# A change to a kernel

A Trainium2 kernel in raw Bass for eight cores. Each change is traced through the code before it is run; then its result is given, and at the end why.

## The inputs

The reference program's inputs, by name, type and shape, before any split over the cores:

~~~text
x: float32 [8, 512, 512]
condB_theta: float32 [8]
condB_phi: float32 [8]
itok_B_34_63: int32 [8]
fside_Bx16xSxS_0: float32 [8, 16, 512, 512]
itok_B_0_15: int32 [8]
condB_dt: float32 [8]
mask_Bx1xSxS_bk0: bool [8, 1, 512, 512]
L1_cond_W_ada: float32 [512, 1024]
L1_cond_b_ada: float32 [1024]
L1_cond_Wq: float32 [512, 512]
L1_cond_bq: float32 [512]
L1_cond_Wk: float32 [512, 512]
L1_cond_bk: float32 [512]
L1_cond_Wv: float32 [512, 512]
L1_cond_bv: float32 [512]
L1_cond_Wo: float32 [512, 512]
L1_cond_bo: float32 [512]
L1_cond_W1: float32 [512, 2048]
L1_cond_b1: float32 [2048]
L1_cond_W2: float32 [2048, 512]
L1_cond_b2: float32 [512]
L1_cond_g2: float32 [512]
L1_cond_beta2: float32 [512]
L2_cond_down_W: float32 [128, 512]
L2_cond_down_b: float32 [128]
L2_cond_up_W: float32 [512, 128]
L2_cond_up_b: float32 [512]
L2_cond_expert_W: float32 [16, 128, 128]
L2_cond_expert_b: float32 [16, 128]
L2_cond_domain_emb: float32 [16, 128]
L2_cond_ln_gamma: float32 [512]
L2_cond_ln_beta: float32 [512]
L3_cond_A_grid: float32 [2, 512, 512]
L3_cond_B_grid: float32 [3, 512, 512]
~~~

## The kernel

This version passes the check below. Parts that the changes do not touch are left out, as marked.

~~~python
import math
from contextlib import ExitStack
import concourse.bass as bass
import concourse.mybir as mybir
from concourse.alu_op_type import AluOpType as ALU
ACT = mybir.ActivationFunctionType
F32 = mybir.dt.float32
F32R = mybir.dt.float32r
BF16 = mybir.dt.bfloat16
I32 = mybir.dt.int32
U8 = mybir.dt.uint8
P = 128
S = 512
D = 512
T = S // P
DT = D // P
HEADS = 16
DH = D // HEADS
GH = P // DH
GROUPS = HEADS // GH
STEPS = GROUPS * T
UNITS = STEPS * GH
# ... lines 23 to 25 left out
FQ = FT // QUARTERS
# ... lines 27 to 38 left out
COL_BK = COL_BQ + GROUPS
COL_DOWN_B = COL_BK + GROUPS
# ... lines 41 to 47 left out
ROW_BV, ROW_BO, ROW_G2, ROW_BETA2 = range(4)
# ... lines 49 to 54 left out
EDGE_ROWS = 2 * LAST
ORDER = (0, LAST, 1, 2)
ENDS = (1, 2, LAST, 0)
JOB_X, JOB_Q0, JOB_K0 = 0, T, T + 1
JOB_V = T + 4
JOB_QK = JOB_V + T
OUTPUT_GROUPS = [range(GROUPS // 2), range(GROUPS // 2, GROUPS - 1), range(GROUPS - 1, GROUPS)]
EARLY_STAGES = len(OUTPUT_GROUPS) - 1
# ... lines 63 to 74 stand in the diff
    if g == 1:
        return range(which - 1, which)
    first = g * T * GH - 23 + 7 * which
    return range(first, first + 4)
def slot_taken(g, which):
    return slot_project(g, which)[-1] + 1
def slot_oa(stage, j):
    if stage == 0:
        return slot_taken(GROUPS - 1, 1) + 1 + (len(OUTPUT_GROUPS[0]) + 1) * j + j // 3
    return (OUTPUT_GROUPS[stage][-1] + 1) * T * GH + 2 + GH * j
# ... lines 85 to 91 stand in the diff
    return JOB_QK + 2 * (g - 2) if g >= 2 else JOB_Q0 + 2 * g
def job_k(g):
    return job_q(g) + 1
def by_rows(array):
# ... lines 96 to 102 left out
def three(hi_lo_left, hi_lo_right):
    return [(hi_lo_left[i], hi_lo_right[j]) for i, j in HI_LO]
class Shared:
    def __init__(self, nc, ctx):
        def sb(name, shape, dt=F32):
            return ctx.enter_context(nc.sbuf_tensor(name, shape, dt))
        def sem(name):
            return ctx.enter_context(nc.semaphore(name))
# ... lines 111 to 125 left out
        self.banks = [ctx.enter_context(nc.psum_tensor(f"shared{i}", [P, 512], F32)) for i in range(SCORE_BANKS)]
    def slot(self, n, part, tiles=DT):
        size = DT * D
        return self.weights[:, n, part * size:(part + 1) * size].rearrange("p (t n) -> p t n", t=tiles)
# ... lines 130 to 132 left out
def attention(nc, a, shared, h):
    with ExitStack() as ctx:
        def sb(name, shape, dt=F32, at=ctx):
            return at.enter_context(nc.sbuf_tensor("at_" + name, shape, dt))
        def sem(name):
            return ctx.enter_context(nc.semaphore("at_" + name))
        def bank(name):
            return ctx.enter_context(nc.psum_tensor("at_" + name, [P, 512], F32))
        ident, x1, raw = shared.ident, shared.x1, shared.raw
# ... lines 142 to 164 stand in the diff
        minus_mean, offset = sb("minus_mean", [P, T]), sb("offset", [P, T])
        angle, turns, waves = (sb(n, [P, 2, 4]) for n in ("angle", "turns", "waves"))
# ... lines 167 to 180 stand in the diff
        neg_max, sums, spoilt, recip = ([sb(f"{n}{i}", [P, GH]) for i in range(2)]
                                        for n in ("neg_max", "sums", "spoilt", "recip"))
# ... lines 183 to 192 stand in the diff
        norm_rows_in = sem("norm_rows_in")
        ada_in = [sem(f"ada_in{i}") for i in range(DT)]
        raw_in = [sem(f"raw_in{i}") for i in range(3)]
        x_in, mask_landed = [sem(f"x_in{i}") for i in range(2)], sem("mask_landed")
        bias_landed = [sem(f"bias_landed{i}") for i in range(SLOTS)]
# ... lines 198 to 200 left out
        stats_made, rstd_chain, rstd_made, x_ready = sem("stats_made"), sem("rstd_chain"), sem("rstd_made"), sem("x_ready")
        residual_made, residual_chain, residual_scaled = sem("residual_made"), sem("residual_chain"), sem("residual_scaled")
        means_negated, offset_made = sem("means_negated"), sem("offset_made")
        unshifted_made, values_rounded = sem("unshifted_made"), sem("values_rounded")
# ... lines 205 to 225 stand in the diff
        def load_bias(engine, s):
            g, t, slot = s // T, s % T, s % SLOTS
            engine.dma_start(probs[:, slot * GH:(slot + 1) * GH, :],
                             bias_tiles[g * GH:(g + 1) * GH, t].rearrange("h p k -> p h k")).then_inc(bias_landed[slot], 16)
        def bias_seen(engine, s):
            engine.wait_ge(bias_landed[s % SLOTS], 16 * (s // SLOTS + 1))
        def job_bank(n):
# ... lines 233 to 263 stand in the diff
                sp.dma_start(shared.columns[:, :], a["columns"]).then_inc(trig_in, 16)
                sp.dma_start(ada_row[:, :], a["L1_cond_b_ada"].rearrange("(o n) -> o n", o=1)).then_inc(row_in, 16)
                for i in range(2):
                    sp.dma_start(x1[:, i * HX:(i + 1) * HX, :], by_rows(a["x"])[:, i * HX:(i + 1) * HX, :]).then_inc(x_in[i], 16)
# ... lines 268 to 272 left out
                sp.dma_start(raw_q, by_tiles("L1_cond_Wq")).then_inc(raw_in[0], 16)
                sp.dma_start(mask_in[:, :, :], by_rows(a["mask"])).then_inc(mask_landed, 16)
                sp.dma_start(raw_v, by_tiles("L1_cond_Wv")).then_inc(raw_in[2], 16)
                def load_w1(q):
# ... lines 277 to 303 stand in the diff
            def _(pool):
                g_ = nc.gpsimd
                identity(nc, pool, shared.padded, ident, zeroed).then_inc(shared.ident_made, 1)
                g_.memset(shared.power[:, :], -0.5).then_inc(shared.ident_made, 1)
                g_.memset(shared.eps[:, :], EPS).then_inc(shared.ident_made, 1)
                def inverse_deviation(n):
                    t = n % T
                    pool.wait_ge(stats_made, 2 * n + 2)
                    g_.tensor_tensor(rstd[:, t:t + 1], moments[:, t, 1:2], shared.eps[:, :], ALU.add).then_inc(rstd_chain, 1)
                    pool.wait_ge(rstd_chain, n + 1)
                    g_.tensor_tensor(rstd[:, t:t + 1], rstd[:, t:t + 1], shared.power[:, :], ALU.pow).then_inc(rstd_made, 1)
                def masked(u):
# ... lines 316 to 318 left out
                    g_.tensor_tensor(tile, tile, masked_add[:, s % T, :], ALU.add).then_inc(bias_masked, 1)
# ... lines 320 to 330 left out
                for t in range(T):
                    pool.wait_ge(residual_scaled, t + 1)
                    g_.tensor_tensor(x1[:, t, :], x1[:, t, :], bo, ALU.add).then_inc(residual_made, 1)
                pool.wait_ge(mask_made, 1)
                for u in ON_POOL:
# ... lines 336 to 342 left out
            def _(dve):
# ... lines 344 to 359 left out
                for c in range(2):
                    then(v.tensor_scalar(turns[:, c, :], angle[:, c, :], 1 / (2 * math.pi), 0.25 * c, ALU.mult, ALU.add))
                then(v.tensor_scalar(turns[:, :, :], turns[:, :, :], ROUND, None, ALU.add))
                then(v.tensor_scalar(turns[:, :, :], turns[:, :, :], ROUND, None, ALU.subtract))
                for part in (TWO_PI_A, TWO_PI_B, TWO_PI_C):
                    then(v.scalar_tensor_tensor(angle[:, :, :], turns[:, :, :], -part, angle[:, :, :], ALU.mult, ALU.add))
                then(v.tensor_scalar(angle[:, 1, :], angle[:, 1, :], math.pi / 2, None, ALU.add))
                v.tensor_scalar(angle[:, :, :], angle[:, :, :], PI_IN, -PI_IN, ALU.min, ALU.max).then_inc(waved, 1)
                then(v.tensor_scalar(bq[:, :], bq_raw, DH ** -0.5, None, ALU.mult))
                dve.wait_ge(row_in, 16)
                v.tensor_scalar(ada_row[:, 0:D], ada_row[:, 0:D], 1.0, None, ALU.add).then_inc(ones_made, 1)
                dve.wait_ge(shared.ident_made, 3)
                v.tensor_copy(ident_bf[:, :], ident[:, :]).then_inc(consts, 1)
                def rotate(i):
                    half = slice(i * HX, (i + 1) * HX)
                    for c in range(2):
# ... lines 376 to 378 left out
                        v.scalar_tensor_tensor(first, first, cos, rot[:, 0, c, half, :], ALU.mult, ALU.add).then_inc(rotated, 1)
# ... lines 380 to 392 left out
                def take_columns():
                    for c, row in enumerate((scale_row, shift_row)):
                        dve.wait_ge(cond_made, c + 1)
                        v.tensor_tensor(diagonal[:, c, :, :], row[:, :].rearrange("p (n t) -> p t n", t=DT),
                                        ident[:, :].rearrange("p (o n) -> p o n", o=1).to_broadcast([P, DT, P]), ALU.mult).then_inc(cond_chain, 1)
                    for c in range(2):
                        dve.wait_ge(cond_chain, c + 1)
                        v.tensor_reduce(cond_cols[:, c * DT:(c + 1) * DT], diagonal[:, c, :, :],
                                        mybir.AxisListType.X, ALU.add).then_inc(cond_taken, 1)
                    dve.wait_ge(cond_taken, 2)
                def in_order(row):
                    return row.rearrange("p (f c) -> p f c", c=4)
                def scale_residual(t):
                    if t == 0:
                        dve.wait_ge(job_taken, JOB_X + DT)
# ... lines 408 to 410 left out
                    v.tensor_tensor(x1[:, t, :], unshifted[:, t, :], shift_row[:, :], ALU.add).then_inc(residual_scaled, 1)
                def take_rest(job, nth, lo, hi, bias=None):
                    dve.wait_ge(rounded, nth)
                    source = in_shape(job_bank(job), lo)
                    if bias is None:
                        v.tensor_tensor(lo, source, hi.bitcast(F32), ALU.subtract).then_inc(hid_taken if job in JOB_H else job_taken, 1)
                    else:
                        v.scalar_tensor_tensor(lo, source, bias, hi.bitcast(F32), ALU.add, ALU.subtract).then_inc(job_taken, 1)
                def rest_q(g):
                    take_rest(job_q(g), T + 2 * g + 1, q_parts(g)[1], q_parts(g)[0], bq[:, g:g + 1])
                def rest_k(g):
                    take_rest(job_k(g), T + 2 * g + 2, k_parts(g)[1], k_parts(g)[0], bk[:, g:g + 1])
                def columns_of(part, j):
                    return part[:, :, j * P:(j + 1) * P]
                take_columns()
                for t in range(DT):
# ... lines 427 to 430 left out
                    v.tensor_scalar(xt[1][:, t, :], unshifted[:, t, :], cond_cols[:, DT + t:DT + t + 1], None, ALU.add).then_inc(job_taken, 1)
                dve.wait_ge(weights_rounded, QUERIES_ROUNDED)
                v.scalar_tensor_tensor(wq[1], raw_q, DH ** -0.5, wq[0].bitcast(F32), ALU.mult, ALU.subtract).then_inc(queries_split, 1)
# ... lines 434 to 437 left out
                def take_v(t):
                    if t == 0:
                        dve.wait_ge(rows_in, 16)
                    dve.wait_ge(job_filled, JOB_V + t + 1)
# ... lines 442 to 454 stand in the diff
                    dve.wait_ge(probs_turned, u + 1)
                    if s >= 2:
                        dve.wait_ge(ctx_ready, s - 1)
                    v.tensor_copy(probs_t[s % 2][:, head, :, :].rearrange("p t k -> p (t k)"),
                                  ps_p[u % 2][:, :]).then_inc(turned_taken[u % 2], 1)
                def spoil(s):
                    dve.wait_ge(scores_biased, GH * (s + 1))
                    v.tensor_scalar(spoilt[s % 2][:, :], neg_max[s % 2][:, :], 1.0e10, 0.0, ALU.mult, ALU.mult).then_inc(recip_made, 1)
                def invert(s):
                    dve.wait_ge(probs_ready, GH * (s + 1))
# ... lines 465 to 467 left out
                def join_spoilt(s):
                    dve.wait_ge(recip_made, 2 * s + 2)
                    v.tensor_tensor(recip[s % 2][:, :], recip[s % 2][:, :], spoilt[s % 2][:, :], ALU.add).then_inc(recip_ready, 1)
                def take_ctx(s):
                    g, t = s // T, s % T
                    dve.wait_ge(recip_copied, s + 1)
                    v.tensor_tensor(ctx_t[:, g, t * P:(t + 1) * P], ps_ctx[s % 2], recip_b[s % 2][:, :],
                                    ALU.mult).then_inc(ctx_taken, 1)
                def round_w1(q, t):
                    if t == 0:
                        last = (JOB_V + T - 1, job_q(GROUPS - 1), job_k(GROUPS - 1), job_k(GROUPS - 1))[q]
# ... lines 479 to 481 left out
                def new_x1_a(stage, j):
# ... lines 483 to 485 left out
                    else:
                        dve.wait_ge(job_taken, n - T + 1)
                    dve.wait_ge(job_filled, n + 1)
                    v.tensor_tensor(x1[:, j, :], job_bank(n)[:, :], x1[:, j, :], ALU.add).then_inc(job_taken, 1)
                def new_x1(j):
                    dve.wait_ge(job_taken, JOB_OA + T * (EARLY_STAGES - 1) + j + 1)
                    dve.wait_ge(job_filled, JOB_O[j] + 1)
                    v.tensor_tensor(x1[:, j, :], job_bank(JOB_O[j])[:, :], x1[:, j, :], ALU.add).then_inc(job_taken, 1)
                    dve.wait_ge(job_taken, JOB_O[j] + 1)
# ... lines 495 to 497 left out
                def scale_normal(j):
                    dve.wait_ge(stats_made, 2 * (T + j) + 2)
                    if j == 0:
                        dve.wait_ge(norm_rows_in, 16)
                        dve.wait_ge(probs_turned, UNITS)
                    v.scalar_tensor_tensor(normed[j], x1[:, j, :], moments[:, j, 0:1], g2,
                                           ALU.subtract, ALU.mult).then_inc(hid_scaled, 1)
                def rest_h(j):
                    take_rest(JOB_H[j], T + 2 * GROUPS + j + 1, columns_of(h[1], j), columns_of(h[0], j))
                last_steps = UNITS + TAKE + 2
                for t in range(last_steps):
                    if t < UNITS:
# ... lines 510 to 513 left out
                    if 0 <= t - TAKE < UNITS and (t - TAKE) % GH in DVE_HEADS:
                        take_turned(t - TAKE)
                    step = t // GH - 1
                    if t % GH == 0 and 1 <= step <= STEPS:
                        join_spoilt(step - 1)
                    if t % GH == 0 and 0 <= step < STEPS:
                        spoil(step)
                    if t % GH == GH - 1 and 0 <= step < STEPS:
                        invert(step)
                    for g in range(1, GROUPS):
# ... lines 524 to 529 left out
                    if t >= TAKE_CTX and (t - TAKE_CTX) % GH == 0 and (t - TAKE_CTX) // GH < STEPS:
                        take_ctx((t - TAKE_CTX) // GH)
                    for q, at in enumerate(W1_AT):
                        if 0 <= t - at - 1 < DT and q not in W1_ON_POOL:
                            rest_w1(dve, nc.vector, q, [t - at - 1])
                        if 0 <= t - at < DT:
                            round_w1(q, t - at)
# ... lines 537 to 540 left out
                    for j in range(T - 1):
                        if t == slot_o(j) + 1 and t < UNITS + 2:
# ... lines 543 to 545 left out
                take_ctx(STEPS - 1)
# ... lines 547 to 554 left out
            def _(act):
                def round_job(job, out, bias=0.0):
                    if job in JOB_H:
                        act.wait_ge(hid_filled, JOB_H.index(job) + 1)
                    else:
                        act.wait_ge(job_filled, job + 1)
                    source = in_shape(job_bank(job), out)
# ... lines 562 to 572 stand in the diff
                    act.wait_ge(scores_biased, u + 1)
                    tile = probs[:, u % RING, :]
                    nc.scalar.activation(tile, tile, ACT.Exp, scale=-1.0, bias=neg_max[s % 2][:, head:head + 1],
                                         accum_out=sums[s % 2][:, head:head + 1]).then_inc(probs_ready, 1)
                def take_turned(u):
                    s, head = u // GH, u % GH
                    act.wait_ge(probs_turned, u + 1)
                    if s >= 2:
                        act.wait_ge(ctx_ready, s - 1)
                    nc.scalar.copy(probs_t[s % 2][:, head, :, :].rearrange("p t k -> p (t k)"),
                                   ps_p[u % 2][:, :]).then_inc(turned_taken[u % 2], 1)
                def copy_recip(s):
                    act.wait_ge(recip_spread, s + 1)
                    if s >= 2:
                        act.wait_ge(ctx_taken, s - 1)
                    nc.scalar.copy(recip_b[s % 2][:, :], ps_recip[s % 2]).then_inc(recip_copied, 1)
# ... lines 589 to 592 left out
                def turn_x(i):
                    half = slice(i * HX, (i + 1) * HX)
# ... lines 595 to 618 left out
                round_weights(raw_in[0], raw_q, wq, DH ** -0.5)
                act.wait_ge(mask_landed, 16)
                nc.scalar.activation(masked_add[:, :, :], mask_in[:, :, :], ACT.Identity, scale=MASKED).then_inc(mask_made, 1)
# ... lines 622 to 625 left out
                for t in range(UNITS + TAKE):
                    for g in range(1, GROUPS):
                        if t == slot_taken(g, 0):
                            round_q(g)
                        if t == slot_taken(g, 1):
                            round_k(g)
                    if 0 <= t - TAKE < UNITS and (t - TAKE) % GH not in DVE_HEADS:
# ... lines 633 to 640 stand in the diff
                    if t >= CONTEXT and (t - CONTEXT) % GH == 0:
                        copy_recip((t - CONTEXT) // GH)
                for s in range((UNITS + TAKE - CONTEXT - 1) // GH + 1, STEPS - 1):
                    copy_recip(s)
                def make_divisor(j):
                    act.wait_ge(rstd_made, T + j + 1)
                    if j == 0:
                        act.wait_ge(probs_turned, UNITS)
                    nc.scalar.activation(divisors[j], ident[:, :], ACT.Identity, scale=rstd[:, j:j + 1]).then_inc(divisor_made, 1)
                make_divisor(0)
                copy_recip(STEPS - 1)
                for j in range(1, T):
                    make_divisor(j)
                    round_job(JOB_H[j - 1], h[0][:, :, (j - 1) * P:j * P])
                nc.scalar.activation(unused[:, :], shared.power[:, :], ACT.Gelu_apprx_sigmoid)
                round_job(JOB_H[LAST], h[0][:, :, LAST * P:])
            @block.tensor
            def _(pe):
                def bank_free(n):
                    before = [k for k in range(n) if job_bank(k) is job_bank(n)]
                    if before:
# ... lines 662 to 669 stand in the diff
                        bank_free(n)
                    for k in range(first, last):
                        lhs, rhs = products[k]
                        product = nc.tensor.matmul(job_bank(n)[:, :], lhs, rhs, start=(k == 0), stop=(k == len(products) - 1))
                    if last == len(products):
                        product.then_inc(job_filled, 1)
                def project(which, g, first=0, last=None):
                    w, cols = (wq, wk)[which], slice(g * P, (g + 1) * P)
                    job((job_q, job_k)[which](g), [(w[i][:, t, cols], xt[j][:, t, :]) for i, j in HI_LO for t in range(DT)],
                        first, last)
                def values(t):
                    cols = slice(t * P, (t + 1) * P)
                    job(JOB_V + t, [(xt[i][:, k, cols], wv[j][:, k, :]) for i, j in HI_LO for k in range(DT)])
                def turn_tile(n, source):
                    bank_free(n)
# ... lines 685 to 716 stand in the diff
                        pe.wait_ge(residual_scaled, T)
                    if u >= 2:
                        pe.wait_ge(turned_taken[u % 2], u // 2)
                    for t in range(T):
                        last = nc.tensor.transpose(ps_p[u % 2][:, t * P:(t + 1) * P],
                                                   probs[:, u % RING, t * P:(t + 1) * P], ident[:, :])
                    last.then_inc(probs_turned, 1)
                def context(s):
                    g = s // T
                    if s < 2:
# ... lines 727 to 734 stand in the diff
                            last = nc.tensor.matmul(ps_ctx[s % 2][head * DH:(head + 1) * DH, :], v_sb[:, t, col:col + DH],
                                                    probs_t[s % 2][:, head, t, :], start=(t == 0), stop=(t == T - 1))
                    last.then_inc(ctx_ready, 1)
                def spread(s):
                    pe.wait_ge(recip_ready, s + 1)
                    for head in range(GH):
                        last = nc.tensor.matmul(ps_recip[s % 2][head * DH:(head + 1) * DH, :],
                                                recip[s % 2][:, head:head + 1].to_broadcast([P, DH]), ident[:, :],
                                                start=True, stop=True)
                    last.then_inc(recip_spread, 1)
                def turn_normed(j):
                    n = JOB_H[j]
                    if j == 0:
                        pe.wait_ge(norm_rows_in, 16)
                    bank_free(n)
                    for last, source, matrix in ((False, beta2, ident[:, :]), (True, normed[j], divisors[j])):
# ... lines 751 to 753 left out
                        for t in range(DT):
                            product = nc.tensor.matmul(job_bank(n)[:, t * P:(t + 1) * P], source[:, t * P:(t + 1) * P], matrix,
                                                       start=not last and t == 0, stop=last and t == DT - 1)
                    product.then_inc(hid_filled, 1)
                def output_a(stage, j, k):
                    groups = OUTPUT_GROUPS[stage]
                    if k == 0:
                        pe.wait_ge(wo_in, 16)
                        pe.wait_ge(ctx_taken, groups[-1] * T + j + 1)
                    job(JOB_OA + T * stage + j, [(ctx_t[:, g, j * P:(j + 1) * P], wo[:, g, :]) for g in groups], k, k + 1)
                def output(j):
                    pe.wait_ge(ctx_taken, STEPS - T + j + 1)
                    job(JOB_O[j], [(ctx_t[:, GROUPS - 1, j * P:(j + 1) * P], wo[:, GROUPS - 1, :])])
                def keep_warm(count):
                    for _ in range(count):
                        nc.tensor.matmul(ps_ctx[0], ident[:, :], ident[:, :], start=True, stop=True)
                pe.wait_ge(shared.ident_made, 3)
                keep_warm(WARM_UP[0])
                def cond_rows(lhs, rhs, start=False, stop=False):
                    for c, out in enumerate((scale_row, shift_row)):
                        product = nc.tensor.matmul(out[:, :], lhs, rhs[:, c * D:(c + 1) * D], start=start, stop=stop)
                        if stop:
                            product.then_inc(cond_made, 1)
# ... lines 777 to 791 left out
                for which, landed in ((1, KEYS_ROUNDED), (0, QUERIES_ROUNDED)):
                    pe.wait_ge(weights_rounded, landed)
                    for t in range(DT):
                        pe.wait_ge(rounded, t + 1)
                        project(which, 0, t, t + 1)
                    for t in range(DT):
                        pe.wait_ge(job_taken, JOB_X + t + 1)
                        project(which, 0, DT + t, DT + t + 1)
                for which in range(2):
# ... lines 801 to 808 stand in the diff
                        if t == slot_v(0):
                            pe.wait_ge(values_split, 1)
                        values(t - slot_v(0))
                    if 0 <= t - CONTEXT < UNITS and (t - CONTEXT) % GH == 0:
                        context((t - CONTEXT) // GH)
                        spread((t - CONTEXT) // GH)
# ... lines 815 to 818 left out
                    for g in range(1, GROUPS):
                        for which in range(2):
                            slots = slot_project(g, which)
                            if t in slots:
                                share = len(HI_LO) * DT // len(slots)
                                project(which, g, (t - slots[0]) * share, (t - slots[0] + 1) * share)
# ... lines 825 to 831 left out
                pe.wait_ge(scores_biased, UNITS)
# ... lines 833 to 837 left out
FED = SCORE_BANKS
FIRST_TOKENS, LAST_TOKENS = slice(0, S // 2), slice(S // 2, S)
def feed(nc, shared, h, i, tokens):
    n, part = i // FQ, slice(i % FQ * P, (i % FQ + 1) * P)
    pairs = [pair for t in range(DT) for pair in
             three([shared.slot(n, k)[:, t, part] for k in range(2)], [h[k][:, t, tokens] for k in range(2)])]
    for k, (lhs, rhs) in enumerate(pairs):
        last = nc.tensor.matmul(shared.banks[i % SCORE_BANKS][:, tokens], lhs, rhs, start=(k == 0 and tokens.start == 0),
                                stop=(k == len(pairs) - 1 and tokens.stop == S))
    return last
def feed_forward(nc, a, shared, h, out_dram):
    with ExitStack() as ctx:
        def sb(name, shape, dt=F32, at=ctx):
            return at.enter_context(nc.sbuf_tensor("ff_" + name, shape, dt))
        def sem(name):
            return ctx.enter_context(nc.semaphore("ff_" + name))
        def bank(name):
            return ctx.enter_context(nc.psum_tensor("ff_" + name, [P, 512], F32))
        ident, x1, raw, columns = shared.ident, shared.x1, shared.raw, shared.columns
        stats, moments, rstd = shared.stats, shared.moments, shared.rstd
        w2 = [[shared.slot(q, part, FQ) for part in range(2)] for q in range(QUARTERS)]
        by_row = sb("by_row", [P, T, 2, D])
        with ExitStack() as early:
            act32 = sb("act32", [P, 2, S], at=early)
            raw2 = sb("raw2", [P, FQ, D], at=early)
            b2 = sb("b2", [P, D], at=early)
        with ExitStack() as late:
            cols, neighbours = sb("cols", [P, 2, W], at=late), sb("neighbours", [P, D], at=late)
            x2t, mix_grid, q = sb("x2t", [P, DT, P], at=late), sb("mix_grid", [P, D], at=late), sb("q", [P, W], at=late)
        sb("under_acts", [P, 2 * S + FQ * D + D])
        by_col = sb("by_col", [P, T, 2, D])
        centre = raw
        acts = [sb(f"act_{part}", [P, FT, S], F32R) for part in ("hi", "lo")]
        rows = sb("rows", [P, 3, D])
        up_b, gamma, beta = (rows[:, n, :] for n in (ROW_UP_B, ROW_GAMMA, ROW_BETA))
# ... lines 873 to 880 left out
        LOWER = 32
# ... lines 882 to 886 left out
        ps_f = shared.banks
        acc = [bank(f"acc{i}") for i in range(2)]
        ps_t, ps_d, ps_u = bank("ps_t"), bank("ps_d"), bank("ps_u")
# ... lines 890 to 916 left out
        with nc.Block() as block:
            @block.sync
            def _(sp):
# ... lines 920 to 922 left out
                sp.dma_start(b2[:, :], a["L1_cond_b2"].partition_broadcast(P)).then_inc(b2_in, 16)
                sp.dma_start(down_t[:, :, :], a["down_t"].rearrange("(t p) n -> p t n", p=P)).then_inc(adapter_in, 16)
                sp.dma_start(up_t[:, :], a["up_t"]).then_inc(adapter_in, 16)
                sp.dma_start(rows[:, :, :], a["adapter_rows"].partition_broadcast(P)).then_inc(rows_in, 16)
                sp.dma_start(edges[:, :, :].rearrange("p a b -> p (a b)"), a["edge_weights"].partition_broadcast(P)).then_inc(consts, 16)
# ... lines 928 to 944 left out
                def load_edge(n, edge, row):
                    first = edge * LOWER + 2 * n
                    sp.dma_start(edge_rows[first:first + 2, :], by_row[row:row + 1, ORDER[n], :, :]).then_inc(edge_in, 16)
# ... lines 948 to 952 left out
                for n, t in enumerate(ENDS):
# ... lines 954 to 957 left out
            def _(pool):
                g_ = nc.gpsimd
                pool.wait_ge(rows_in, 16)
                for n, t in enumerate(ORDER):
                    pool.wait_ge(turned, n + 1)
                    g_.tensor_tensor(x1[:, t, :], x1[:, t, :], up_b, ALU.add).then_inc(x2_biased, 1)
                    if n == LAST:
                        pool.wait_ge(rows_made, 2 * LAST)
                        g_.tensor_tensor(neighbours[:, :], dn(t - 1), up(t + 1), ALU.add).then_inc(neighbours_made, 1)
                    pool.wait_ge(stats_made, 2 * n + 2)
                    g_.tensor_tensor(rstd[:, t:t + 1], moments[:, t, 1:2], shared.eps[:, :], ALU.add).then_inc(rstd_chain, 1)
# ... lines 969 to 980 left out
                g_.tensor_tensor(centre[:, t, :], centre[:, t, :], neighbours[:, :], ALU.add).then_inc(centre_made, 1)
            @block.vector
            def _(dve):
# ... lines 984 to 989 left out
                def prepare_experts():
# ... lines 991 to 996 left out
                    then(v.tensor_scalar(unpicked[:, :], valid[:, :], -1.0, 1.0, ALU.mult, ALU.add))
                    then(v.tensor_tensor(shifts[:, 0, :], columns[:, COL_EXPERT_B:COL_EXPERT_B + EXPERTS], pick_b[:, :], ALU.mult))
                    then(v.tensor_tensor(shifts[:, 1, :], columns[:, COL_DOMAIN_E:COL_DOMAIN_E + EXPERTS], pick_e[:, :], ALU.mult))
                    then(v.tensor_reduce(shift[:, :], shifts[:, :, :], mybir.AxisListType.XY, ALU.add))
# ... lines 1001 to 1003 left out
                def add_expert(e):
                    then(v.scalar_tensor_tensor(expert[(e + 1) % 2][:, :], experts[:, e, :], pick_b[:, e:e + 1],
                                                expert[e % 2][:, :], ALU.mult, ALU.add))
                def rest_w2(n, half, split):
                    dve.wait_ge(w2_rounded, n + 1)
                    tiles = slice(half * FQ // 2, (half + 1) * FQ // 2)
# ... lines 1010 to 1019 left out
                for i in range(FT):
# ... lines 1021 to 1024 left out
                    if i == 2:
                        dve.wait_ge(b2_in, 16)
                        v.tensor_tensor(x1[:, :, :], x1[:, :, :], b2[:, :].unsqueeze(1).to_broadcast([P, T, D]), ALU.add).then_inc(x1_biased, 1)
                    if i % FQ in (1, 2) and i > FQ:
                        rest_w2(i // FQ - 1, i % FQ - 1, w2_split)
                    if i in EXPERTS_AT:
                        first = EXPERTS_AT.index(i) * FQ
                        for e in range(first, first + FQ):
                            add_expert(e)
                    if i == EXPERTS_AT[-1]:
                        v.sem_inc(expert_made, 1)
                        for n, diagonal in enumerate(diagonals):
# ... lines 1037 to 1045 left out
                def add(out, first, second):
                    return v.tensor_tensor(out, first, second, ALU.add)
                def grids_sum():
                    dve.wait_ge(w2_split, 2 * (QUARTERS - 1))
                    dve.wait_ge(grid_chain, 3)
                    v.scalar_tensor_tensor(centre[:, :, :], by_row[:, :, 1, :], 2.0, by_col[:, :, 0, :], ALU.mult, ALU.add).then_inc(grids_made, 1)
                    dve.wait_ge(grids_made, 1)
                    add(centre[:, :, :], centre[:, :, :], by_col[:, :, 1, :]).then_inc(grids_made, 1)
                def new_x2(n):
# ... lines 1055 to 1058 left out
                    add(x1[:, t, :], acc[n % 2][:, :], x1[:, t, :]).then_inc(x2_made, 1)
                def field(n):
# ... lines 1061 to 1064 left out
                    add(f, ps_u[:, :], f).then_inc(y_made, 1)
# ... lines 1066 to 1071 left out
                def end_field(n):
# ... lines 1073 to 1076 left out
                    v.scalar_tensor_tensor(ps_u[:, :], f, rstd[:, t:t + 1], beta, ALU.mult, ALU.add).then_inc(f_made, 1)
                def row_fields(n):
# ... lines 1079 to 1092 left out
                    v.scalar_tensor_tensor(q[:, 0:W:D + 1], q[:, 0:W:D + 1], 3.0, q[:, 3:D - 1:D - 5], ALU.mult, ALU.add).then_inc(row_chain, 1)
# ... lines 1094 to 1098 left out
                    v.scalar_tensor_tensor(dn(t), slope[:, :], -1.0, dn(t), ALU.mult, ALU.add).then_inc(rows_made, 1)
                    add(up(t), slope[:, :], up(t)).then_inc(rows_made, 1)
                def edge_columns(n):
                    dve.wait_ge(cols_made, 2 * n + 2)
                    for c, (out, first) in enumerate(((0, 1), (D + 1, D + 1 - T))):
                        v.tensor_tensor(col_p[:, c, :, :], cols[:, :, first:first + T],
                                        edges[:, c, :].rearrange("p (a k) -> p a k", a=2), ALU.mult).then_inc(edge_chain, 1)
                    for c, out in enumerate((0, D + 1)):
                        dve.wait_ge(edge_chain, 4 * n + c + 1)
                        v.tensor_reduce(cols[:, 1 - c, out:out + 1], col_p[:, c, :, :], mybir.AxisListType.XY, ALU.add).then_inc(edge_chain, 1)
                def add_columns(n, u, signal):
# ... lines 1110 to 1116 left out
                    v.scalar_tensor_tensor(c, neighbours_of, half_dt[:, 0:1], c, ALU.mult, ALU.add).then_inc(signal, 1)
# ... lines 1118 to 1123 left out
                for n, t in enumerate(ORDER):
# ... lines 1125 to 1135 left out
            def _(act):
# ... lines 1137 to 1151 left out
                for n, t in enumerate(ORDER):
# ... lines 1153 to 1164 left out
                for n, diagonal in enumerate(slope_diagonals):
# ... lines 1166 to 1179 left out
            def _(pe):
                for i in range(FT):
# ... lines 1182 to 1185 left out
                    last = feed(nc, shared, h, i, LAST_TOKENS if i < FED else slice(0, S))
# ... lines 1187 to 1212 left out
                for n, t in enumerate(ORDER):
# ... lines 1214 to 1255 left out
                for edge, out in enumerate((first_out, last_out)):
                    part = slice(edge * LOWER, edge * LOWER + EDGE_ROWS)
# ... lines 1258 to 1271 left out
def constants():
# ... lines 1273 to 1277 left out
    for n, t in enumerate(ORDER):
        for edge, pair in enumerate(weights(t)):
            row = (0, P - 1)[edge]
# ... lines 1281 to 1295 left out
        shared = Shared(nc, ctx)
        with ExitStack() as scope:
            h = [scope.enter_context(nc.sbuf_tensor(f"h_{part}", [P, DT, S], F32R)) for part in ("hi", "lo")]
        attention(nc, a, shared, h)
        feed_forward(nc, a, shared, h, out_dram)
def kernel(**inputs):
# ... lines 1302 to 1319 left out
    def columns_of(c):
        ints = np.array([given["itok_B_34_63"][c], given["itok_B_0_15"][c]], np.int32).view(np.float32)
        scalars = np.array([given["condB_theta"][c], given["condB_phi"][c], given["condB_dt"][c]], np.float32)
        rows = np.broadcast_to(np.concatenate([scalars, ints]), (P, 5))
# ... lines 1324 to 1343 left out
~~~

## The check

Each version is built for the chip and then run in the instruction-level simulator with its race detector on. The run must end, and the outputs must be finite and agree with the reference within bounds. A version can fail by a data race, a semaphore race, a deadlock, NaN or inf, wrong values, a read of memory that it has not written, or a refusal by the build. The simulator fills memory that was never written with NaN and refuses most reads of bytes that still belong to an earlier tile.

## Change 1, to the kernel above

~~~diff
--- before.py
+++ after.py
@@ -63,12 +63,11 @@
 JOB_OA = JOB_QK + 2 * (GROUPS - 2)
 JOB_O = range(JOB_OA + EARLY_STAGES * T, JOB_OA + (EARLY_STAGES + 1) * T)
 JOB_H = range(JOB_O[-1] + 1, JOB_O[-1] + 1 + T)
-SLOTS = 5
+SLOTS = 8
 RING = SLOTS * GH
 SCORE_BANKS = 3
-TURN, TAKE, CONTEXT, TAKE_CTX = 3, 3, 9, 11
+TURN, TAKE, CONTEXT, TAKE_CTX = 4, 4, 9, 11
 DVE_HEADS = (1,)
-UNSTACKED = 2 * GH
 def slot_v(t):
     return 1 + t
 def slot_project(g, which):
@@ -85,7 +84,7 @@
 def slot_o(j):
     return UNITS + (0, GH, GH + 2, GH + 3)[j]
 W1_ON_POOL = (0, QUARTERS - 1)
-W1_AT, W1_LOADED = (14, 30, 43, 53), (8, 11, 14)
+W1_AT, W1_LOADED = (14, 30, 43, 53), (3, 6, 9)
 W1_FIRST_REST = 23
 ON_POOL = range(3, UNITS, 2)
 def job_q(g):
@@ -142,23 +141,22 @@
         stats, moments, rstd = shared.stats, shared.moments, shared.rstd
         wv, wq, wk, xt = ([shared.slot(n, part) for part in range(2)] for n in (SLOT_V, SLOT_QW, SLOT_KW, SLOT_X))
         bq_raw, bk = (shared.columns[:, c:c + GROUPS] for c in (COL_BQ, COL_BK))
-        KR = 3 * DH
         with ExitStack() as early:
             w_ada = sb("w_ada", [P, DT, 2 * D], at=early)
             mask_in = sb("mask_in", [P, T, S], U8, at=early)
             ada_row = sb("ada_row", [1, 2 * D], at=early)
             ones = sb("ones", [1, P], at=early)
-            sb("beside_stacks", [P, 3 * DT * S - DT * 2 * D - T * S // 4 - 2 * D - P], at=early)
+            sb("beside_parts", [P, 4 * S - T * S // 4 - 2 * D - P], at=early)
             rot = sb("rot", [P, 2, 2, T, P], at=early)
             unshifted = rot[:, :, :, :, :].rearrange("p a b t n -> p (a b t n)").rearrange("p (t n) -> p t n", t=DT)
             diagonal = unshifted[:, 0:2, :].rearrange("p c (t n) -> p c t n", t=DT)
         with ExitStack() as late:
             sb("under_h", [P, 2 * DT * S], at=late)
-        stacks = [[sb(f"{n}_stack{i}", [KR, GH, S], F32R) for n in "qk"] for i in range(2)]
-        q_stack, k_stack = [s[0] for s in stacks], [s[1] for s in stacks]
+        parts_of = [None, [[sb(f"odd_{n}_{part}", [P, S], F32R)[:, :] for part in ("hi", "lo")] for n in "qk"]]
+        wo = sb("wo", [P, DT, D])
+        parts_of[0] = [[sb(f"even_{n}_{part}", [P, S], F32R)[:, :] for part in ("hi", "lo")] for n in "qk"]
         rows = sb("rows", [P, 4, D])
         bv, bo, g2, beta2 = (rows[:, n, :] for n in (ROW_BV, ROW_BO, ROW_G2, ROW_BETA2))
-        wo = sb("wo", [P, DT, D])
         masked_add, ident_bf = sb("masked_add", [P, T, S], BF16), sb("ident_bf", [P, P], BF16)
         bq = sb("bq", [P, GROUPS])
         cond_cols = sb("cond_cols", [P, 2 * DT])
@@ -167,14 +165,11 @@
         unused = sb("unused", [P, 1])
         step_x, silu = sb("step_x", [P, 2]), sb("silu", [P, DT])
         v_sb = sb("v_sb", [P, T, D])
-        later_q, later_k = ([sb(f"{n}_{part}", [P, S], F32R)[:, :] for part in ("hi", "lo")] for n in "qk")
-        with ExitStack() as early:
-            first_q, first_k = ([sb(f"first_{n}_{part}", [P, S], F32R, at=early)[:, :] for part in ("hi", "lo")] for n in "qk")
         ctx_t = sb("ctx_t", [P, GROUPS, S])
         def q_parts(g):
-            return later_q if g else first_q
+            return parts_of[g % 2][0]
         def k_parts(g):
-            return later_k if g else first_k
+            return parts_of[g % 2][1]
         probs = sb("probs", [P, RING, S])
         normed, divisors = [probs[:, j, :] for j in range(T)], [probs[:, T + j, 0:P] for j in range(T)]
         probs_t = [sb(f"probs_t{i}", [P, GH, T, P]) for i in range(2)]
@@ -183,10 +178,10 @@
         recip_b = [sb(f"recip_b{i}", [P, P]) for i in range(2)]
         raw_v, raw_k = (p[:, :, :, :].rearrange("p a b c -> p a (b c)") for p in probs_t)
         raw_q = ctx_t[:, :, :]
-        ps_s = shared.banks
+        ps_s = shared.banks + [bank("ps_s3")]
         ps_p = [bank(f"ps_p{i}") for i in range(2)]
-        ps_x = [bank(f"ps_x{i}") for i in range(2)]
-        ps_ctx, ps_recip = ([bank[:, n * P:(n + 1) * P] for bank in ps_x] for n in range(2))
+        ps_x = bank("ps_x")
+        ps_ctx, ps_recip = ([ps_x[:, n * P:(n + 1) * P] for n in pair] for pair in ((0, 1), (2, 3)))
         ps_m = bank("ps_m")
         scale_row, shift_row = ps_p
         trig_in, row_in, rows_in, wo_in = sem("trig_in"), sem("row_in"), sem("rows_in"), sem("wo_in")
@@ -205,21 +200,15 @@
         mask_made, bias_masked = sem("mask_made"), sem("bias_masked")
         rounded, weights_rounded = sem("rounded"), sem("weights_rounded")
         queries_split, keys_split, values_split = sem("queries_split"), sem("keys_split"), sem("values_split")
-        stacked = [[sem(f"{n}_stacked{i}") for n in "qk"] for i in range(2)]
         job_filled, job_taken = sem("job_filled"), sem("job_taken")
-        scores_ready, scores_biased, probs_ready = sem("scores_ready"), sem("scores_biased"), sem("probs_ready")
+        scores_ready = [sem(f"scores_ready{i}") for i in range(GH)]
+        scores_biased, probs_ready = sem("scores_biased"), sem("probs_ready")
         probs_turned = sem("probs_turned")
         turned_taken = [sem(f"turned_taken{i}") for i in range(2)]
         recip_made, recip_ready, recip_spread, recip_copied = sem("recip_made"), sem("recip_ready"), sem("recip_spread"), sem("recip_copied")
         ctx_ready, ctx_taken = sem("ctx_ready"), sem("ctx_taken")
         hid_scaled, divisor_made, hid_taken = sem("hid_scaled"), sem("divisor_made"), sem("hid_taken")
         hid_filled = sem("hid_filled")
-        STACKS = 16 * 3 * GH
-        FIRST, SECOND = range(GH // 2), range(GH // 2, GH)
-        STACK_AT = {}
-        for n in range(2, GROUPS):
-            for after, which, heads in zip((3, 4, 5, 6), (0, 0, 1, 1), (FIRST, SECOND) * 2):
-                STACK_AT.setdefault((n - 1) * T + after, []).append((n, which, heads))
         bias_tiles = a["fside_Bx16xSxS_0"].rearrange("h (p t) k -> h t p k", t=T)
         x4 = x1[:, :, :].rearrange("p t (c f) -> p t c f", c=4)
         HX = T // 2
@@ -233,31 +222,17 @@
             if n < JOB_Q0:
                 return (ps_m, ps_s[2], ps_s[1], ps_s[0])[n]
             if n >= JOB_O[0]:
-                return (ps_m, ps_p[0], ps_m, ps_p[1], ps_x[0], ps_p[0], ps_m, ps_x[1])[n - JOB_O[0]]
-            if n in (JOB_K0 + 1, JOB_K0 + 2):
-                return ps_x[JOB_K0 + 2 - n]
-            if n >= JOB_QK or n % 2 == 0:
+                return (ps_m, ps_p[0], ps_m, ps_p[1], ps_s[GH - 1], ps_p[0], ps_m, ps_x)[n - JOB_O[0]]
+            if n >= JOB_QK:
                 return ps_m
-            return ps_x[1] if n > JOB_K0 else ps_x[0]
+            return (ps_m, ps_x, ps_x, ps_m, ps_x, ps_m, ps_x, ps_m)[n - JOB_Q0]
         def in_shape(bank, out):
             return bank[:, :] if len(out.shape) == 2 else bank[:, :].rearrange("p (t n) -> p t n", t=T)
-        def stacks_landed(engine, g, which):
-            engine.wait_ge(stacked[g % 2][which], STACKS * (g // 2 + 1))
         def rest_w1(engine, ops, q, tiles=range(DT)):
             for t in tiles:
                 engine.wait_ge(shared.w1_rounded, DT * q + t + 1)
                 ops.tensor_tensor(shared.slot(q, 1)[:, t, :], raw[:, t, :], shared.slot(q, 0)[:, t, :].bitcast(F32),
                                   ALU.subtract).then_inc(shared.w1_split, 1)
-        def stack(engine, g, which, heads):
-            parts, out, order = ((q_parts(g), q_stack, (0, 0, 1)), (k_parts(g), k_stack, (0, 1, 0)))[which]
-            job = (job_q, job_k)[which](g)
-            engine.wait_ge(job_taken, job + 1)
-            if g >= 2:
-                engine.wait_ge(scores_ready, (g - 1) * T * GH)
-            for head in heads:
-                for row, part in enumerate(order):
-                    engine.dma_start(out[g % 2][row * DH:(row + 1) * DH, head, :].bitcast(F32),
-                                     parts[part][head * DH:(head + 1) * DH, :].bitcast(F32)).then_inc(stacked[g % 2][which], 16)
         with nc.Block() as block:
             @block.sync
             def _(sp):
@@ -277,27 +252,22 @@
                     if q:
                         sp.wait_ge(shared.w1_split, DT * q)
                     sp.dma_start(raw[:, :, :], a["L1_cond_W1"][:, q * D:(q + 1) * D].rearrange("(t p) n -> p t n", p=P)).then_inc(shared.w1_in, 16)
-                for s in range(STEPS):
-                    if s < SLOTS:
-                        load_bias(sp, s)
-                    else:
-                        sp.wait_ge(probs_turned, GH * (s - SLOTS) + GH)
+                for s in range(SLOTS):
+                    load_bias(sp, s)
                     if s == 0:
                         sp.dma_start(rows[:, ROW_BV:ROW_BO + 1, :], a["attention_rows"][ROW_BV:ROW_BO + 1].partition_broadcast(P)).then_inc(rows_in, 16)
-                    for group, which, heads in STACK_AT.get(s, []):
-                        stack(sp, group, which, heads)
-                    if s in W1_LOADED:
-                        load_w1(W1_LOADED.index(s) + 1)
-                    if s == SLOTS - 1:
-                        stack(sp, 0, 0, range(GH))
+                    if s == 2:
                         load_w1(0)
-                        stack(sp, 1, 0, range(GH))
+                    if s == 4:
+                        sp.wait_ge(residual_scaled, T)
                         sp.dma_start(wo[:, :, :], by_tiles("L1_cond_Wo")).then_inc(wo_in, 16)
-                        sp.wait_ge(residual_scaled, T)
-                        stack(sp, 1, 1, range(GH))
+                    if s == 5:
                         sp.dma_start(shared.ids[:, :], a["expert_ids"].partition_broadcast(P)).then_inc(shared.expert_in, 16)
                         sp.dma_start(shared.experts[:, :, :], a["experts_t"]).then_inc(shared.expert_in, 16)
-                        sp.dma_start(rows[:, ROW_G2:ROW_BETA2 + 1, :], a["attention_rows"][ROW_G2:ROW_BETA2 + 1].partition_broadcast(P)).then_inc(norm_rows_in, 16)
+                sp.dma_start(rows[:, ROW_G2:ROW_BETA2 + 1, :], a["attention_rows"][ROW_G2:ROW_BETA2 + 1].partition_broadcast(P)).then_inc(norm_rows_in, 16)
+                for q, s in enumerate(W1_LOADED, 1):
+                    sp.wait_ge(probs_turned, GH * (s + 1))
+                    load_w1(q)
                 sp.wait_ge(shared.w1_split, DT * QUARTERS)
                 sp.dma_start(raw[:, :, :], a["L1_cond_W2"][0:D].rearrange("(t p) n -> p t n", p=P)).then_inc(shared.w2_in[0], 16)
             @block.gpsimd
@@ -442,13 +412,13 @@
                     v.tensor_tensor(v_sb[:, t, :], job_bank(JOB_V + t)[:, :], bv, ALU.add).then_inc(job_taken, 1)
                 def bias_and_max(u):
                     s, head = u // GH, u % GH
-                    dve.wait_ge(scores_ready, u + 1)
+                    dve.wait_ge(scores_ready[head], s + 1)
                     if u in ON_POOL:
                         dve.wait_ge(bias_masked, ON_POOL.index(u) + 1)
                     else:
                         bias_seen(dve, s)
                     tile = probs[:, u % RING, :]
-                    v.tensor_tensor_reduce(tile, ps_s[u % SCORE_BANKS][:, :], tile, -1.0, 3.0e38, ALU.add, ALU.min,
+                    v.tensor_tensor_reduce(tile, ps_s[head][:, :], tile, -1.0, 3.0e38, ALU.add, ALU.min,
                                            neg_max[s % 2][:, head:head + 1]).then_inc(scores_biased, 1)
                 def take_turned(u):
                     s, head = u // GH, u % GH
@@ -562,11 +532,11 @@
                     nc.scalar.activation(out, source, ACT.Identity, bias=bias).then_inc(rounded, 1)
                 def round_q(g):
                     if g >= 2:
-                        stacks_landed(act, g - 1, 0)
+                        act.wait_ge(scores_ready[GH - 1], T * (g - 1))
                     round_job(job_q(g), q_parts(g)[0], bq[:, g:g + 1])
                 def round_k(g):
                     if g >= 2:
-                        stacks_landed(act, g - 1, 1)
+                        act.wait_ge(scores_ready[GH - 1], T * (g - 1))
                     round_job(job_k(g), k_parts(g)[0], bk[:, g:g + 1])
                 def exponent(u):
                     s, head = u // GH, u % GH
@@ -633,8 +603,6 @@
                         take_turned(t - TAKE)
                     if t < UNITS:
                         exponent(t)
-                    if t < GH:
-                        stack(act, 0, 1, [t])
                     if t >= TAKE and (t - TAKE) % GH == GH - 1 and (t - TAKE) // GH + SLOTS < STEPS:
                         act.wait_ge(probs_turned, t - TAKE + 1)
                         load_bias(act, (t - TAKE) // GH + SLOTS)
@@ -662,8 +630,10 @@
                         pe.wait_ge(job_taken, before[-1] + 1)
                     if n in (JOB_O[1], JOB_O[3]):
                         pe.wait_ge(turned_taken[0 if n == JOB_O[1] else 1], UNITS // 2)
-                    if n in (JOB_H[0], JOB_H[3]):
-                        pe.wait_ge(ctx_taken, STEPS if n == JOB_H[3] else STEPS - 1)
+                    if n == JOB_H[0]:
+                        pe.wait_ge(scores_biased, UNITS)
+                    if n == JOB_H[3]:
+                        pe.wait_ge(ctx_taken, STEPS)
                 def job(n, products, first=0, last=None):
                     last = len(products) if last is None else last
                     if first == 0:
@@ -685,32 +655,26 @@
                     for t in range(DT):
                         last = nc.tensor.transpose(job_bank(n)[:, t * P:(t + 1) * P], source[:, t * P:(t + 1) * P], ident[:, :])
                     last.then_inc(job_filled, 1)
-                def scores(u):
-                    s, head = u // GH, u % GH
+                def scores(s):
                     g, t = s // T, s % T
-                    if u == 0:
+                    if s == 0:
                         pe.wait_ge(mask_made, 1)
                         pe.wait_ge(consts, 1)
-                        pe.wait_ge(job_taken, JOB_K0 + 1)
-                    if u == UNSTACKED or g and u % (T * GH) == 0:
-                        for which in range(2):
-                            stacks_landed(pe, g, which)
-                    if u >= SCORE_BANKS:
-                        pe.wait_ge(scores_biased, u - SCORE_BANKS + 1)
-                    if u < UNSTACKED:
-                        rows_of = slice(head * DH, (head + 1) * DH)
-                        products = three([part[rows_of, t * P:(t + 1) * P] for part in q_parts(0)],
-                                         [part[rows_of, :] for part in k_parts(0)])
-                    else:
-                        products = [(q_stack[g % 2][:KR, head, t * P:(t + 1) * P], k_stack[g % 2][:KR, head, :])]
-                    for k, (lhs, rhs) in enumerate(products):
-                        product = nc.tensor.matmul(ps_s[u % SCORE_BANKS][:, :], lhs, rhs, start=(k == 0),
-                                                   stop=u in ON_POOL and k == len(products) - 1)
-                    if u in ON_POOL:
-                        product.then_inc(scores_ready, 1)
-                        return
-                    nc.tensor.matmul(ps_s[u % SCORE_BANKS][:, :], ident_bf[:, :], masked_add[:, t, :],
-                                     start=False, stop=True).then_inc(scores_ready, 1)
+                    if t == 0:
+                        pe.wait_ge(job_taken, job_k(g) + 1)
+                    if s:
+                        pe.wait_ge(scores_biased, GH * s)
+                    for k, (i, j) in enumerate(((0, 0), (0, 1), (1, 0))):
+                        for head in range(GH):
+                            rows_of, alone = slice(head * DH, (head + 1) * DH), GH * s + head in ON_POOL
+                            product = nc.tensor.matmul(ps_s[head][:, :], q_parts(g)[i][rows_of, t * P:(t + 1) * P], k_parts(g)[j][rows_of, :],
+                                                       start=(k == 0), stop=alone and k == 2)
+                            if alone and k == 2:
+                                product.then_inc(scores_ready[head], 1)
+                    for head in range(GH):
+                        if GH * s + head not in ON_POOL:
+                            nc.tensor.matmul(ps_s[head][:, :], ident_bf[:, :], masked_add[:, t, :],
+                                             start=False, stop=True).then_inc(scores_ready[head], 1)
                 def turn(u):
                     pe.wait_ge(probs_ready, u + 1)
                     if u < 2:
@@ -727,8 +691,8 @@
                         pe.wait_ge(job_taken, JOB_V + T)
                     for i in range(2):
                         pe.wait_ge(turned_taken[i], 2 * s + 2)
-                    if s >= 2:
-                        pe.wait_ge(ctx_taken, s - 1)
+                    if s:
+                        pe.wait_ge(ctx_taken, s)
                     for t in range(T):
                         for head in range(GH):
                             col = g * P + head * DH
@@ -801,8 +765,8 @@
                     pe.wait_ge((queries_split, keys_split)[which], 1)
                     project(which, 0, 2 * DT)
                 for t in range(-1, slot_o(LAST) + 1):
-                    if 0 <= t < UNITS:
-                        scores(t)
+                    if 0 <= t < UNITS and t % GH == 0:
+                        scores(t // GH)
                     if 0 <= t - TURN < UNITS:
                         turn(t - TURN)
                     if 0 <= t - slot_v(0) < T:
~~~

### Trace

1. Hunks in order.
 - Constants: SLOTS 8, so RING 32; TURN and TAKE 4; UNSTACKED gone; W1_LOADED (3, 6, 9).
 - Buffers: the stacks go. `parts_of[1]` (odd), `wo`, `parts_of[0]` (even) and `rows` follow `under_h`; `beside_parts` is resized; later_/first_ parts go.
 - PSUM: `ps_s` gains `ps_s3`; `ps_x` becomes one bank in four slices.
 - Semaphores: `stacked` goes; `scores_ready` becomes four.
 - `job_bank` has a new table; `stack` and `stacks_landed` go.
 - SP: eight bias loads, with `rows`, W1 and `wo` reordered.
 - DVE, ACT: new scores waits.
 - PE: `scores(s)` does four heads, `context` waits one step sooner, JOB_H waits change.

2. PSUM count: `shared.banks` 3, `ps_s3` 1, `ps_p` 2, `ps_x` 1, `ps_m` 1, together 8 of 8. SCORE_BANKS stays 3, so `feed` still indexes shared banks only.

3. Are the four row tiles of `scores` safe? Each head writes its own bank `ps_s[head]`, so different row tiles do not meet in a bank during the three-part loop. The mask matmul on K=128 follows into heads 0 and 2 (also head 1 at s=0, since ON_POOL starts at 3). The Trainium skill's page on TensorE states that matmuls start and complete in program order. Each bank has one `start` (k == 0), and a pool head stops at k == 2. This closes.

4. Do the split semaphores count right? At s=0, head 3 signals in the loop and heads 0, 1, 2 afterwards; from s=1, heads 1 and 3 signal first. Each semaphore gets one increment per step, and `dve.wait_ge(scores_ready[head], s + 1)` needs exactly that. `scores(s)` waits for `scores_biased` at 4s: 4 at s=1, 60 at s=15. DVE issues `scores_biased` in unit order, so all four banks are read before they are rewritten.

5. May `round_q(2)` overwrite the parts of group 0? It waits for `scores_ready[3]` at 4, signalled by head 3 at s=3. Unit 15 is in ON_POOL, so that is the last k == 2 matmul of the step. The later mask matmuls do not read the parts. For g=3 the wait is 8 and the overwritten group is 1 (steps 4 to 7). `t == 0` in `scores` waits for `job_k(g) + 1`: 6, 8, 14, 16. Closed.

6. Bank `ps_x` now holds contexts and reciprocals. `context(s)` waits for `ctx_taken` at s, and `take_ctx(s-1)` itself waits for `recip_copied` at s. So ACT and DVE have both left the bank before PE writes again. Within a step, ACT reads after `recip_spread` and DVE reads after the copy. A `start` in `spread` clears bits of finished groups only, and the heads occupy separate quadrants. No collision remains.

7. Job table with JOB_Q0 = 4: Q0 m, K0 x, Q1 x, K1 m, V0 x, V1 m, V2 x, V3 m. Q1 waits for `job_taken` at 6, K1 at 5, V0 at 7. The first two contexts wait for JOB_V + T = 12, which covers V2. JOB_H[0] uses `ps_s3` after `scores_biased` at 64, and JOB_H[3] uses `ps_x` after `ctx_taken` at 16. These hold.

8. Can PE, DVE and ACT block each other? `turn(u)` runs at t=u+4 and needs `take_turned(u-2)`, at t=u+2 on DVE or ACT. `context(s)` at t=4s+9 needs `take_ctx(s-1)` at t=4s+7, which needs `copy_recip(s-1)` at t=4s+5 and `spread(s-1)` at the same t. `scores(s+2)` at t=4s+8 needs biases up to unit 4s+7, which precede that `take_ctx` on DVE. At the end, ACT's 68 trips copy steps 0 to 14 and the last is copied explicitly. No cycle appears.

9. Bias ring: SP fills slots 0 to 7, and ACT loads step s+8 after `probs_turned` at 4s+4, so the slot has been read. The W1 waits of 16, 28 and 40 equal the old `GH * (s - SLOTS) + GH` for 8, 11 and 14 with SLOTS 5. `load_w1(0)` loses the `job_taken` wait that stood in `stack`; other users of `raw` before it are not printed.

10. SBUF overlay, in 4-byte words from the start of attention's early region. `w_ada` is 4 × 1024 = 4096, at 0. `mask_in` 512, `ada_row` 1024, `ones` 128 and `beside_parts` 2048 − 512 − 1024 − 128 = 384 end at 6144. `rot` takes 2 × 2 × 4 × 128 = 2048: 6144 to 8192. Then `early` closes. `under_h` is allocated with `at=late`, so it is freed when its own `with` closes, and it pushes nothing up.

11. So the next allocation starts at 0 again. The odd parts take 4 × 512: 0 to 2048. `wo` takes 2048 to 4096, the even parts 4096 to 6144, and `rows` (4 × 512) 6144 to 8192. `rows` therefore lies exactly on `rot`, whose bytes are also `unshifted` and `diagonal`. As a check on the base, the old stacks filled 0 to 8192 with the odd k stack at 6144 to 8192, and the old code placed `sp.wait_ge(residual_scaled, T)` just before `stack(sp, 1, 1, ...)`, the load of precisely those bytes. Old `rows` began at 8192, free of overlay.

12. Who orders the new `rows` write? At `if s == 0:` SP issues the DMA of ROW_BV and ROW_BO, words 6144 to 7168. No wait is printed before it in the bias loop; lines 268 to 272 are unseen. The removal of `stack` cannot help, and `residual_scaled` is awaited only at s == 4, for `wo`. Meanwhile DVE reads `rot` in `rotate`, writes `diagonal` in `take_columns`, and reads `unshifted` in `v.tensor_tensor(x1[:, t, :], unshifted[:, t, :], ...)`. None of these waits for or precedes the DMA by a semaphore. The DMA also overlaps the earlier load of `rot`, and the Trainium skill's DMA page says that two DMAs are ordered only by a completion semaphore. This is an unordered overlap on every schedule.

13. The rest of the overlay. `wo` now lies on the second half of `w_ada`, after `residual_scaled`, long after its reads. The even parts lie on `mask_in`, `ada_row` and `ones`; `mask_in` is read by ACT before the loop, and the place of `round_q(0)` is left out. `h` also lies on the odd parts and `wo`; whether `turn_normed(0)` follows `output(3)` on PE is not printed. Both stand behind the `rows` overlap.

14. Weighing: banks, semaphores and the loop order hold. The `rows` DMA into the live bytes of `rot` and `unshifted` is met first, and a race detector should name it before damaged values reach an output. A stale-tile refusal or wrong values are the alternatives. The forecast is a data race; the doubt lies in the unseen lines and in where the allocator restarts.

Verdict before the run: it fails with a data race (chance of passing: 17 in 100).

### Result

The version failed with a data race.

~~~text
RaceCondition: Single-core race (core 0)
WRITE(at_rot) without proper synchronization with prior op WRITE(at_rows) that updates at_rows_in to 16, but this WRITE only waited on at_rows_in >= 0. The prior op is SDMA packets on HWDGE queue of SP (qSPDynamicHW) engines 0,1,2,3,4,5,6,7,8,9,10,11,12,13,14,15 (#13 on engine 0).
Prior Instruction I-65 :  SP DMACopy out=[dt.float32@at_rows_set:[[2048, 128], [1, 1024]]] in=[dt.float32@in_attention_rows_set:[[0, 128], [1, 1024]]] queue=qSPDynamicHW mode=Copy oob_is_err=True cce_op=AluOpType.bypass single_packet=False ant_dge_precooked=True  update:S[at_rows_in]+=16
Current Instruction I-874 : ACT Activation wait:S[at_x_in0]>=16 out=[dt.float32@at_rot_set:[[2048, 128], [1, 256]]] in=[dt.float32@x1_set+128:[[2048, 128], [512, 2], [1, 128]], 0, dt.float32@at_waves_set+2:[[8, 128], [1, 1]], 0] func=ActivationFunctionType.Identity  update:S[at_turned_x]++1
~~~

## Trying a fix

Step 12 found this. I-65 is the `s == 0` load of `rows` and updates `at_rows_in` to 16; I-874 is ACT's write of `rot`, whose own wait is `at_x_in0` >= 16. `v_sb`, also 2048 words and written later, can take those bytes instead.

~~~diff
--- before.py
+++ after.py
@@ -156,4 +156,5 @@
         wo = sb("wo", [P, DT, D])
         parts_of[0] = [[sb(f"even_{n}_{part}", [P, S], F32R)[:, :] for part in ("hi", "lo")] for n in "qk"]
+        v_sb = sb("v_sb", [P, T, D])
         rows = sb("rows", [P, 4, D])
         bv, bo, g2, beta2 = (rows[:, n, :] for n in (ROW_BV, ROW_BO, ROW_G2, ROW_BETA2))
@@ -165,5 +166,4 @@
         unused = sb("unused", [P, 1])
         step_x, silu = sb("step_x", [P, 2]), sb("silu", [P, DT])
-        v_sb = sb("v_sb", [P, T, D])
         ctx_t = sb("ctx_t", [P, GROUPS, S])
         def q_parts(g):
@@ -409,4 +409,5 @@
                     if t == 0:
                         dve.wait_ge(rows_in, 16)
+                    dve.wait_ge(residual_scaled, t + 1)
                     dve.wait_ge(job_filled, JOB_V + t + 1)
                     v.tensor_tensor(v_sb[:, t, :], job_bank(JOB_V + t)[:, :], bv, ALU.add).then_inc(job_taken, 1)
~~~

`rows` returns to 8192, clear of `rot`, and the space total stays the same. `v_sb[:, t, :]` covers exactly `unshifted[:, t, :]`, whose last read carries `residual_scaled`. The new wait deadlocks only if `take_v(t)` precedes `scale_residual(t)` on DVE; unit 3, which needs Pool past all four residuals, makes that unlikely. The early `load_w1(0)` and the other overlays rest on left-out lines and may hide a second fault. Chance of passing: 62 in 100.

The patched version failed with a data race.

~~~text
RaceCondition: Single-core race (core 0)
WRITE(at_even_q_hi) without proper synchronization with prior op READ(at_mask_in) which is Activation instruction #22, but this WRITE is only synchronized with Activation instructions through #21.
Prior Instruction I-909 : ACT Activation wait:S[at_mask_landed]>=16 out=[dt.bfloat16@at_masked_add_set:[[2048, 128], [1, 2048]]] in=[dt.uint8@at_mask_in_set:[[2048, 128], [1, 2048]], 0, -1000000000000000000000000000000, 0] func=ActivationFunctionType.Identity  update:S[at_mask_made]++1
Current Instruction I-913 : ACT Activation wait:S[at_job_filled]>=5 out=[dt.float32r@at_even_q_hi_set:[[512, 128], [1, 512]]] in=[dt.float32@at_ps_m_set:[[512, 128], [1, 512]], dt.float32@at_bq_set:[[4, 128], [1, 1]], 1, 0] func=ActivationFunctionType.Identity  update:S[at_rounded]++1
~~~

### A second try, on top of the first

The `rows` race is gone from the report and a second one, which it hid, now shows; the first cause stood. I-909 is ACT instruction #22, the masking of `mask_in` into `masked_add`; it raises `at_mask_made`. I-913 is `round_q(0)`: it waits for `at_job_filled` >= 5, that is `JOB_Q0` + 1 with `JOB_Q0` = 4, and writes `even_q_hi`. By the layout, `mask_in` fills words 4096 to 4608, and `even_q_hi`, 512 words at 4096, is laid on it by the change's `parts_of[0]` line. Both run on ACT, but PE's job 4 depends on nothing after #21, so the write is ordered only through #21 and the read may be unfinished. With this layout kept, the repair must supply the completion of I-909 before the write. A wait for `mask_made` at 1 in `round_q(0)` does so. The other even parts lie on `ada_row`, `ones` and filler, whose PE reads precede the job that fills them.

~~~diff
--- before.py
+++ after.py
@@ -533,4 +533,6 @@
                     nc.scalar.activation(out, source, ACT.Identity, bias=bias).then_inc(rounded, 1)
                 def round_q(g):
+                    if g == 0:
+                        act.wait_ge(mask_made, 1)
                     if g >= 2:
                         act.wait_ge(scores_ready[GH - 1], T * (g - 1))
~~~

`mask_made` is raised by I-909, which ACT issues before I-913, so the wait cannot block ACT on its own later work, and it covers instruction #22. No bytes or counts move. The later even parts follow PE's condition products through `job_filled` or `rounded`. What remains uncertain is the part of the run not yet reached: `take_v` waiting for the residual, and `h` over `wo`. Chance of passing: 66 in 100.

The patched version passed the check.

Both waits and the `v_sb` move together pass this check; the version was not run on a chip. `rows` no longer shares bytes with `rot`; `v_sb` does, and `take_v(t)` follows `residual_scaled` at t + 1. `even_q_hi` still lies on `mask_in`, but `round_q(0)` now follows the completion of the mask read. No run tested the `take_v` wait alone. That PE's reads of `ada_row` and `ones` precede the job rests partly on left-out lines.

## Why change 1 failed

The first rule comes from the first message: a compute instruction's write and a DMA's write to the same bytes must be ordered, one after the completion of the other, for instance by a wait on the first one's semaphore or on something that follows such a wait. The passing kernel had the same `rows` DMA, but four 2048-word stacks lay below `rows`, which put it at 8192. Its odd k stack, on `rot`, was loaded after `sp.wait_ge(residual_scaled, T)`.

A chip could be harmed (not run): if the DMA lands first, `rot` overwrites `bv` and `bo`; if it lands in between, it damages `rot`. The skill's DMA page says that only the full completion count shows that the data has landed.

The second rule comes from the second message: on an engine such as ACT, a compute instruction's write over bytes that an earlier compute instruction reads must still be ordered after that read's completion, and issue order does not count. Before the change the first group's q parts lay beyond `v_sb`, away from `mask_in`; the odd q stack lay on those bytes, loaded by DMA after `job_taken` at 7. Harm on a chip from this second pair is not shown.

The trace in hindsight. The forecast was right. Steps 10 to 12 decided it. Step 12 has one false clause, "the earlier load of `rot`": the message shows an ACT Activation writing `rot` from `x1`, and no DMA into `rot` is printed. Step 12 also named DVE's accesses but not this ACT write, the reported pair.

Steps 8, 9, 12 and 13 lean partly on left-out lines; the first result settles that those of step 12 add no order for this pair. Of step 13's two doubts, the even parts on `mask_in` proved a real fault of the failing version, hidden behind the first. Having ACT read `mask_in` earlier was not enough without a wait. The other, `h` over `wo`, raised no report: the patched version keeps `wo` at 2048 to 4096 and passes.

To carry over. When a change reorders or shrinks buffers that reuse a freed scratch region, add up every new offset and check that each buffer now lying on old bytes is first written after a wait covering the last use of those bytes, even where one engine makes both accesses.
